# Prefetching the stored residual rows one step earlier into two SBUF buffers, with the output store moved inside the gate-spreading routine on the sync queue

A Trainium2 kernel in raw Bass, reviewed for correctness before it was run.

## The reference

~~~python
import numpy as np
import jax
import jax.numpy as jnp
def _softmax(x, axis=-1):
    return jax.nn.softmax(x, axis=axis)
def _gelu(x):
    return jax.nn.gelu(x, approximate=True)
def _silu(x):
    return jax.nn.silu(x)
def _sigmoid(x):
    return jax.nn.sigmoid(x)
def _layernorm(x, axis=-1, eps=1e-05):
    m = jnp.mean(x, axis=axis, keepdims=True)
    v = jnp.var(x, axis=axis, keepdims=True)
    return (x - m) / jnp.sqrt(v + eps)
def _scatter_add(tgt, idx, src, axis=0):
    return tgt.at[idx].add(src)
def _segment_sum(src, seg, n):
    return jax.ops.segment_sum(src, seg, n)
kernel_name = 'mk_vit_tower_d1_tok_img256_r4_f80869'
def setup_inputs(seed: int=0):
    np.random.seed(seed)
    _w = jnp.asarray
    def _rec_inputs():
        import jax
        import jax.numpy as jnp
        _rk = jax.random.key(seed)
        x = 7.22013e-05 + 1.00017 * jax.random.normal(jax.random.fold_in(_rk, 1), (16, 1, 224, 224), jnp.float32)
        return x
    x = _rec_inputs()
    def _L0_tok_setup():
        import jax, jax.numpy as jnp
        import numpy as np
        P = 8
        C = 1
        D = 64
        key = jax.random.key(seed)
        k1, k2, k3 = jax.random.split(key, 3)
        x = jax.random.normal(k1, (128, C, 64, 64), dtype=jnp.float32)
        patch_dim = P * P * C
        bound = 1.0 / np.sqrt(patch_dim)
        W = jax.random.uniform(k2, (D, patch_dim), dtype=jnp.float32, minval=-bound, maxval=bound)
        b = jax.random.uniform(k3, (D,), dtype=jnp.float32, minval=-bound, maxval=bound)
        return {'x': x, 'W': W, 'b': b}
    _L0_tok_all = _L0_tok_setup()
    _L0_tok_in = {k: v for k, v in _L0_tok_all.items() if k in ('W', 'b')}
    del _L0_tok_all
    def _L0_attn_setup():
        import jax, jax.numpy as jnp
        import numpy as np
        SEQ, BATCH, IN, HID = (512, 64, 64, 64)
        key = jax.random.key(seed)
        k1, k2, k3, k4, k5 = jax.random.split(key, 5)
        s = 1.0 / np.sqrt(HID)
        return {'x_in': jax.random.normal(k1, (SEQ, BATCH, IN), dtype=jnp.float32), 'W_ih': jax.random.uniform(k2, (HID, IN), jnp.float32, -s, s), 'W_hh': jax.random.uniform(k3, (HID, HID), jnp.float32, -s, s), 'b_ih': jax.random.uniform(k4, (HID,), jnp.float32, -s, s), 'b_hh': jax.random.uniform(k5, (HID,), jnp.float32, -s, s)}
    _L0_attn_all = _L0_attn_setup()
    _L0_attn_in = {k: v for k, v in _L0_attn_all.items() if k in ('W_ih', 'W_hh', 'b_ih', 'b_hh')}
    del _L0_attn_all
    def _L0_ffn_setup():
        import jax, jax.numpy as jnp
        import numpy as np
        B, S, H, F, E, K = (8, 1024, 64, 128, 16, 2)
        EPS = 1e-05
        key = jax.random.key(seed)
        ks = jax.random.split(key, 9)
        sc = 0.02
        return {'x': jax.random.normal(ks[0], (B, S, H), dtype=jnp.float32), 'gate_w': jax.random.normal(ks[1], (H, E), dtype=jnp.float32) * sc, 'gate_b': jnp.zeros((E,), dtype=jnp.float32), 'w1': jax.random.normal(ks[2], (E, H, F), dtype=jnp.float32) * sc, 'b1': jnp.zeros((E, F), dtype=jnp.float32), 'w2': jax.random.normal(ks[3], (E, F, H), dtype=jnp.float32) * sc, 'b2': jnp.zeros((E, H), dtype=jnp.float32), 'gamma': jnp.ones((H,), dtype=jnp.float32), 'beta': jnp.zeros((H,), dtype=jnp.float32)}
    _L0_ffn_all = _L0_ffn_setup()
    _L0_ffn_in = {k: v for k, v in _L0_ffn_all.items() if k in ('gate_w', 'gate_b', 'w1', 'b1', 'w2', 'b2', 'gamma', 'beta')}
    del _L0_ffn_all
    return {'x': x, 'L0_tok_W': _L0_tok_in['W'], 'L0_tok_b': _L0_tok_in['b'], 'L0_attn_W_ih': _L0_attn_in['W_ih'], 'L0_attn_W_hh': _L0_attn_in['W_hh'], 'L0_attn_b_ih': _L0_attn_in['b_ih'], 'L0_attn_b_hh': _L0_attn_in['b_hh'], 'L0_ffn_gate_w': _L0_ffn_in['gate_w'], 'L0_ffn_gate_b': _L0_ffn_in['gate_b'], 'L0_ffn_w1': _L0_ffn_in['w1'], 'L0_ffn_b1': _L0_ffn_in['b1'], 'L0_ffn_w2': _L0_ffn_in['w2'], 'L0_ffn_b2': _L0_ffn_in['b2'], 'L0_ffn_gamma': _L0_ffn_in['gamma'], 'L0_ffn_beta': _L0_ffn_in['beta']}
def reference(x, L0_tok_W, L0_tok_b, L0_attn_W_ih, L0_attn_W_hh, L0_attn_b_ih, L0_attn_b_hh, L0_ffn_gate_w, L0_ffn_gate_b, L0_ffn_w1, L0_ffn_b1, L0_ffn_w2, L0_ffn_b2, L0_ffn_gamma, L0_ffn_beta):
    import jax
    import jax.numpy as jnp
    def _L0_tok_ref(x, W, b):
        import jax, jax.numpy as jnp
        import numpy as np
        P = 8
        C = 1
        D = 64
        B, c, h, w = x.shape
        p = P
        xp = x.reshape(B, c, h // p, p, w // p, p)
        xp = jnp.transpose(xp, (0, 2, 4, 3, 5, 1))
        xp = xp.reshape(B, h // p * (w // p), p * p * c)
        return jnp.einsum('bnk,dk->bnd', xp, W) + b
    def _L0_attn_ref(x_in, W_ih, W_hh, b_ih, b_hh):
        import jax, jax.numpy as jnp
        import numpy as np
        SEQ, BATCH, IN, HID = (512, 64, 64, 64)
        xp = jnp.einsum('tbi,hi->tbh', x_in, W_ih) + b_ih + b_hh
        h0 = jnp.zeros((x_in.shape[1], W_hh.shape[0]), dtype=x_in.dtype)
        def step(h, xp_t):
            h_new = jnp.tanh(xp_t + h @ W_hh.T)
            return (h_new, h_new)
        _, hiddens = jax.lax.scan(step, h0, xp)
        return hiddens
    def _L0_ffn_ref(x, gate_w, gate_b, w1, b1, w2, b2, gamma, beta):
        import jax, jax.numpy as jnp
        import numpy as np
        B, S, H, F, E, K = (8, 1024, 64, 128, 16, 2)
        EPS = 1e-05
        gate_logits = x @ gate_w + gate_b
        topk_vals, topk_idx = jax.lax.top_k(gate_logits, K)
        topk_w = jax.nn.softmax(topk_vals, axis=-1)
        h = jax.nn.relu(jnp.einsum('bsh,ehf->bsef', x, w1) + b1)
        expert_out = jnp.einsum('bsef,efh->bseh', h, w2) + b2
        sel = jnp.take_along_axis(expert_out, topk_idx[:, :, :, None], axis=2)
        moe = jnp.sum(topk_w[..., None] * sel, axis=2)
        y = x + moe
        mu = jnp.mean(y, axis=-1, keepdims=True)
        var = jnp.var(y, axis=-1, keepdims=True)
        return (y - mu) / jnp.sqrt(var + EPS) * gamma + beta
    h = _L0_tok_ref(x, L0_tok_W, L0_tok_b)
    h = h + _L0_attn_ref(_layernorm(h, axis=-1), L0_attn_W_ih, L0_attn_W_hh, L0_attn_b_ih, L0_attn_b_hh)
    h = h + _L0_ffn_ref(_layernorm(h, axis=-1), L0_ffn_gate_w, L0_ffn_gate_b, L0_ffn_w1, L0_ffn_b1, L0_ffn_w2, L0_ffn_b2, L0_ffn_gamma, L0_ffn_beta)
    return h
_drawn_inputs = setup_inputs
def setup_inputs(seed=0):
    import zlib
    import numpy as np
    out = dict(_drawn_inputs(seed))
    spreads = {'L0_ffn_gate_b': (0.0, 0.1),
     'L0_ffn_b1': (0.0, 0.8),
     'L0_ffn_b2': (0.0, 0.1),
     'L0_ffn_gamma': (1.0, 0.2),
     'L0_ffn_beta': (0.0, 0.1)}
    factors = {'L0_ffn_w1': 6.298, 'L0_ffn_w2': 4.721}
    for name, (base, spread) in spreads.items():
        noise = np.random.default_rng([zlib.crc32(name.encode()), seed]).standard_normal(out[name].shape)
        drawn = base * np.exp(spread * noise) if base else spread * noise
        out[name] = jnp.asarray(drawn.astype(out[name].dtype))
    for name, factor in factors.items():
        out[name] = (out[name] * factor).astype(out[name].dtype)
    return out
~~~

## The kernel before

This version passed the check below.

Parts that the change does not touch are left out, as marked.

~~~python
import concourse.bass as bass
from concourse import mybir
from contextlib import ExitStack
def vit_tower_kernel(nc, x_in, tok, cell_w, cell_b, gate_w, gate_b,
                     w1, b1, w2, b2, gamma, beta, out):
    f32 = mybir.dt.float32
    f32r = mybir.dt.float32r
    i32 = mybir.dt.int32
    ALU = mybir.AluOpType
    ACT = mybir.ActivationFunctionType
    X = mybir.AxisListType.X
    D = cell_w.shape[2]
    STEPS = out.shape[0]
    P = out.shape[1]
    TILES = out.shape[2]
    TOK = P * TILES
    HALF = TOK // 2
    E = w1.shape[1]
    Q = E // 2
    F = w1.shape[2]
    K_IN = tok.shape[1] - 1
    PAIRS = (TILES + 1) // 2
    EVEN = 2 * PAIRS
    FIRST = P * PAIRS
    REST = TOK - FIRST
    W = D + 1 + E
    EPS = 1e-5
    FAR = -1.0e30
    RING = 4
    LANES = 3
    PARTS = 4
    assert 2 * D == 128 and K_IN == D and PAIRS * W <= 512 and F == 128 and FIRST <= 512 and HALF <= 512 and EVEN * D <= 512
    assert Q % RING == 0 and (STEPS - 4) % 2 == 0
    gates_dram = nc.dram_tensor("gates_dram", (STEPS, E, EVEN * P), f32)
    h2_dram = nc.dram_tensor("h2_dram", (STEPS, P, TILES, W), f32)
    ctx = ExitStack()
    with ctx:
        def sb(name, shape, dt=f32):
            return ctx.enter_context(nc.sbuf_tensor(name, shape, dt))
        def ps(name, banks):
            return ctx.enter_context(nc.psum_tensor(name, [128, 512 * banks], f32))
        def sem(name):
            return ctx.enter_context(nc.semaphore(name))
        busy = sb("busy", [128, 512], f32r)
        tokt = sb("tokt", [D, K_IN + 1])
        tokw = sb("tokw", [2 * D, W])
        tokb = sb("tokb", [P, W])
        cell = sb("cell", [2 * D, 2, D])
        rbias = sb("rbias", [2 * D, 2])
        rb = sb("rb", [2 * D, 1])
        w1f = sb("w1f", [2 * D, E, F])
        w1hi = sb("w1hi", [2 * D, E, F], f32r)
        w1lo = sb("w1lo", [2 * D, E, F], f32r)
        gw = sb("gw", [D, E])
        b1c = sb("b1c", [F, E])
        w2s = sb("w2s", [F, E, D])
        w2sum = sb("w2sum", [F, E])
        b2f = sb("b2f", [2 * D, Q])
        b2c = sb("b2c", [2 * D, Q])
        gbias = sb("gbias", [P, E])
        gam = sb("gam", [P, D])
        bet = sb("bet", [P, D])
        ident = sb("ident", [128, 128])
        rank_i = sb("rank_i", [P, E], i32)
        rank = sb("rank", [P, E])
        nhalf = sb("nhalf", [P, TILES])
        fold = sb("fold", [2 * D, W])
        cen = sb("cen", [P, TILES, D])
        sq = sb("sq", [P, LANES, TILES, D + 1])
        var = sb("var", [P, LANES, TILES])
        inv_std = sb("inv_std", [P, LANES, TILES])
        xcur = [sb(f"xcur{i}", [2 * D, FIRST]) for i in range(2)]
        h1 = [sb(f"h1_{i}", [P, TILES, W]) for i in range(2)]
        xn1 = sb("xn1", [P, TILES, D])
        state = sb("state", [2 * D, 2, FIRST])
        h2 = sb("h2", [P, TILES, W])
        x2 = sb("x2", [P, TILES, D])
        x2hl = sb("x2hl", [P, TILES, 2, D], f32r)
        xt = [sb(f"xt{i}", [2 * D, TOK], f32r) for i in range(2)]
        lg = sb("lg", [P, TILES, E])
        hit = sb("hit", [P, TILES, E])
        best = [sb(f"best{i}", [P, TILES, E]) for i in range(2)]
        tv = sb("tv", [P, 9, TILES])
        gates = sb("gates", [P, EVEN, E])
        gt = sb("gt", [2 * E, FIRST])
        spread = [sb(f"spread{i}", [2 * D, Q, TOK]) for i in range(2)]
        hexp = [sb(f"hexp{i}", [F, TOK]) for i in range(RING)]
        prod = [sb(f"prod{i}", [2 * D, TOK]) for i in range(RING)]
        acc = [sb(f"acc{i}", [2 * D, TOK]) for i in range(2)]
        h2c = sb("h2c", [P, TILES, W])
        h2b = sb("h2b", [P, TILES, D])
        yn = sb("yn", [P, TILES, D])
        yo = sb("yo", [P, TILES, D])
        pZ = [ps(f"pZ{i}", 2) for i in range(2)]
        pO = ps("pO", 2)
        pA = ps("pA", 1)
        pB = ps("pB", 1)
        class Chain:
            def __init__(self, name, stages):
                self.sem, self.stages = sem(name), stages.split()
            def wait(self, eng, step, stage):
                eng.wait_ge(self.sem, step * len(self.stages) + self.stages.index(stage) + 1)
        EMBED = Chain("embed_stage", "square var rstd")
        TURN = Chain("turn_stage", "norm turned xn1t_odd xn1t")
        STATE = Chain("state_stage", "pre hid_odd hid hid_turned h2_even h2")
        MIX = Chain("mix_stage", "square var rstd x2 hi lo turned_a turned_b xt_a xt_b")
        GATE = Chain("gate_stage", "scaled biased max1 hit1 ranked1 first1 best1 without "
                                   "max2 hit2 ranked2 first2 best2 diff exp den p1 p2 g1 g2 gates turned gt")
        CLOSE = Chain("close_stage", "turned center_a center square var rstd")
        FINISH = Chain("finish_stage", "norm gamma out")
        LAST = Chain("last_close_stage", "turned center square var rstd norm out_a out_b")
        busy_set = sem("busy_set")
        embed_loaded = sem("embed_weights_loaded")
        cell_loaded = sem("cell_weights_loaded")
        gate_loaded = sem("w1_and_gate_weights_loaded")
        experts_loaded = sem("expert_weights_loaded")
        xload = [sem(f"x_loaded_{i}") for i in range(2)]
        consts = sem("constants_set")
        rb_set = sem("rb_set")
        rank_set = sem("rank_set")
        w1_high = sem("w1_high_parts")
        w1_low = sem("w1_low_parts")
        h1_biased = sem("h1_biased")
        tokb_made = sem("embed_bias_made")
        weights_made = sem("centred_weights_made")
        h1_made = sem("h1_made")
        h1_kept = sem("h1_kept")
        h2_stored = sem("h2_stored")
        h2_loaded = sem("h2_loaded")
        h2b_set = sem("h2b_set")
        gamma_applied = sem("last_gamma_applied")
        gt_stored = sem("gates_stored")
        first_spread = sem("first_pair_spread")
        spread_in = [sem(f"spread_loaded_{i}") for i in range(PARTS)]
        w2_summed = sem("w2_summed")
# ... lines 136 to 142 left out
        summed = sem("product_summed")
        stored = sem("out_stored")
        def halves(tensor):
            return tensor[:, :].rearrange("p (b c) -> p b c", b=2)[:, :, 0:HALF]
# ... lines 147 to 160 left out
        def over_d(ap):
            return ap.unsqueeze(2).to_broadcast([P, TILES, D])
        def over_e(ap):
            return ap.unsqueeze(2).to_broadcast([P, TILES, E])
        def over_tiles(ap, n):
            return ap.unsqueeze(1).to_broadcast([P, TILES, n])
        def known(value, bound):
            return isinstance(value, int) and value < bound
        def run(eng, body):
            body(0, 0, experts=True, gate=True, mix=True, embed=True)
            for t in range(1, STEPS - 3, 2):
                body(t, 1, experts=True, gate=True, mix=True, embed=True, close=True)
                body(t + 1, 0, experts=True, gate=True, mix=True, embed=True, close=True)
            body(STEPS - 3, 1, experts=True, gate=True, mix=True, close=True)
            body(STEPS - 2, 0, experts=True, gate=True, close=True)
            body(STEPS - 1, 1, experts=True, close=True)
        LAST_PARTS = (slice(0, PAIRS), slice(PAIRS, TILES))
        block = ctx.enter_context(nc.Block())
        embed_loads = [(gw[:, :], gate_w), (tokt[:, :], tok)]
        cell_loads = [(cell[:, :, :], cell_w), (rbias[:, :], cell_b)]
        gate_loads = [(w1f[0:D, :, :], w1), (w1f[D:2 * D, :, :], w1),
                      (gbias[:, :], gate_b.partition_broadcast(P))]
        expert_loads = [(b1c[:, :], b1), (w2s[:, :, :], w2), (b2f[:, :], b2),
                         (gam[:, :], gamma.partition_broadcast(P)), (bet[:, :], beta.partition_broadcast(P))]
        CELL_LOADED = 16 * len(cell_loads)
        GATE_LOADED = 16 * len(gate_loads)
        EXPERTS_LOADED = 16 * len(expert_loads)
        fills = [(fold[:, 0:D], -1.0 / D), (fold[:, D:D + 1], 1.0 / D),
                 (ident[:, :], 0.0), (sq[:, :, :, D:D + 1], EPS), (nhalf[:, :], -0.5), (state[:, :, :], 0.0),
                 (gates[:, :, :], 0.0)]
        FOLD_SET, EPS_SET, STATE_SET = 4, 6, 8
        RANK_SET, IDENT_SET = len(fills) + 3, len(fills) + 4
        @block.sync
        def _(sp):
            def load_x(s):
                if not known(s, 2):
                    sp.wait_ge(h1_made, s - 2 + 1)
                for k, (first, n) in enumerate(((0, FIRST), (FIRST, REST))):
                    sp.dma_start(xcur[s % 2][k * D:(k + 1) * D, 0:n],
                                 x_in[:, bass.ds(s * TOK + first, n)]).then_inc(xload[s % 2], 16)
            def keep_h2(s):
                STATE.wait(sp, s, "h2")
                sp.dma_start(h2_dram[bass.ds(s, 1), :, :, :].rearrange("s p i d -> (s p) i d"),
                             h2[:, :, :]).then_inc(h2_stored, 16)
            def fetch_h2(s):
                if not known(s, 1):
                    sp.wait_ge(h2b_set, 2 * s)
                sp.wait_ge(h2_stored, 16 * s + 16)
                sp.dma_start(h2c[:, :, :], h2_dram[bass.ds(s, 1), :, :, :].rearrange("s p i d -> (s p) i d"))\
                    .then_inc(h2_loaded, 16)
            def spread_gates(s, par):
                GATE.wait(sp, s, "gt")
                rows = gates_dram[bass.ds(s, 1), :, :].rearrange("s e (i c) -> (s e) i c", i=PAIRS)
                for k in range(2):
                    n = TILES // 2 + 1 - k
                    sp.dma_start(rows[:, 0:n, k * P:(k + 1) * P],
                                 gt[k * E:(k + 1) * E, 0:n * P].rearrange("e (i p) -> e i p", p=P))\
                        .then_inc(gt_stored, 16)
                sp.wait_ge(gt_stored, 32 * s + 32)
                if not known(s, 2):
                    sp.wait_ge(p_ready, (s - 1) * 2 * Q)
                pieces = [(part * (Q // PARTS), Q // PARTS, spread_in[part]) for part in range(PARTS)]
                if known(s, 1):
                    pieces[0:1] = [(0, 1, first_spread), (1, Q // PARTS - 1, spread_in[0])]
                for q0, n, landed in pieces:
                    for k in range(2):
                        src = gates_dram[bass.ds(s, 1), :, 0:TOK].rearrange("s (q k) n -> k s q n", k=2)[k]
                        sp.dma_start(spread[par][k * D:(k + 1) * D, q0:q0 + n, :],
                                     src[:, q0:q0 + n, :].to_broadcast([D, n, TOK])).then_inc(landed, 16)
            def store(s):
                FINISH.wait(sp, s, "out")
                sp.dma_start(out[bass.ds(s, 1), :, :, :].rearrange("s p i d -> (s p) i d"), yo[:, :, :])\
                    .then_inc(stored, 16)
            def body(t, par, experts=False, gate=False, mix=False, embed=False, close=False):
                if embed and known(t + 4, STEPS):
                    load_x(t + 4)
                if close and not known(t, 2):
                    fetch_h2(t - 2)
                if mix:
                    keep_h2(t + 2)
                if gate:
                    spread_gates(t + 1, 1 - par)
                if close and not known(t, 2):
                    store(t - 2)
                if known(STEPS - 1 - t, 1):
                    fetch_h2(t - 1)
                    fetch_h2(t)
                    store(t - 1)
            load_x(0)
            for dst, src in embed_loads:
                sp.dma_start(dst, src).then_inc(embed_loaded, 16)
            for dst, src in cell_loads:
                sp.dma_start(dst, src).then_inc(cell_loaded, 16)
            load_x(1)
            for dst, src in gate_loads:
                sp.dma_start(dst, src).then_inc(gate_loaded, 16)
            load_x(2)
            for dst, src in expert_loads:
                sp.dma_start(dst, src).then_inc(experts_loaded, 16)
            load_x(3)
            keep_h2(0)
            spread_gates(0, 0)
            keep_h2(1)
            run(sp, body)
            for stage, some in zip(("out_a", "out_b"), LAST_PARTS):
                LAST.wait(sp, 0, stage)
                sp.dma_start(out[STEPS - 1, :, some, :], yo[:, some, :]).then_inc(stored, 16)
            sp.wait_ge(stored, 16 * STEPS + 32)
        @block.gpsimd
        def _(pool):
            for k, (dst, value) in enumerate(fills[:2]):
                if k:
                    pool.wait_ge(consts, k)
                nc.gpsimd.memset(dst, value).then_inc(consts, 1)
            for k in range(2):
                pool.wait_ge(consts, 2 + k)
                rows = fold[k * D:(k + 1) * D, 0:D]
                nc.gpsimd.affine_select(out=rows, in_=rows, compare_op=ALU.not_equal, fill=1.0 - 1.0 / D,
                                        base=0, pattern=[[-1, D]], channel_multiplier=1).then_inc(consts, 1)
            for k, (dst, value) in enumerate(fills[2:]):
                pool.wait_ge(consts, FOLD_SET + k)
                nc.gpsimd.memset(dst, value).then_inc(consts, 1)
            pool.wait_ge(consts, RANK_SET - 1)
            nc.gpsimd.iota(rank_i[:, :], pattern=[[-1, E]], base=E, channel_multiplier=0).then_inc(consts, 1)
            pool.wait_ge(consts, RANK_SET)
            nc.gpsimd.affine_select(out=ident[:, :], in_=ident[:, :], compare_op=ALU.not_equal, fill=1.0,
                                    base=0, pattern=[[-1, 128]], channel_multiplier=1).then_inc(consts, 1)
            pool.wait_ge(consts, IDENT_SET)
            nc.gpsimd.memset(yo[:, :, :], 0.0).then_inc(stored, 16)
            def rstd(chain, s, lane):
                chain.wait(pool, s, "var")
                if chain is EMBED and not known(s, 1):
                    TURN.wait(pool, s - 1, "norm")
                nc.gpsimd.tensor_tensor(inv_std[:, lane, :], var[:, lane, :], nhalf[:, :], ALU.pow)\
                    .then_inc(chain.sem, 1)
            def bias_h1(s, par):
                pool.wait_ge(h1_kept, 2 * s + 2)
                nc.gpsimd.tensor_tensor(h1[par][:, :, :], h1[par][:, :, :], over_tiles(tokb[:, :], W), ALU.add)\
                    .then_inc(h1_biased, 1)
            def add_beta(s):
                pool.wait_ge(experts_loaded, EXPERTS_LOADED)
                pool.wait_ge(h2_loaded, 16 * s + 16)
                if not known(s, 1):
                    FINISH.wait(pool, s - 1, "out")
                nc.gpsimd.tensor_tensor(h2b[:, :, :], h2c[:, :, 0:D], over_tiles(bet[:, :], D), ALU.add)\
                    .then_inc(h2b_set, 1)
            def add_mean(s):
                pool.wait_ge(h2b_set, 2 * s + 1)
                nc.gpsimd.tensor_tensor(h2b[:, :, :], h2b[:, :, :], h2c[:, :, D:D + 1].to_broadcast([P, TILES, D]),
                                        ALU.add).then_inc(h2b_set, 1)
            def apply_gamma(s):
                FINISH.wait(pool, s, "norm")
                nc.gpsimd.tensor_tensor(yn[:, :, :], yn[:, :, :], over_tiles(gam[:, :], D), ALU.mult)\
                    .then_inc(FINISH.sem, 1)
            def close_out(s):
                FINISH.wait(pool, s, "gamma")
                pool.wait_ge(h2b_set, 2 * s + 2)
                pool.wait_ge(stored, 16 * s + 16)
                nc.gpsimd.tensor_tensor(yo[:, :, :], yn[:, :, :], h2b[:, :, :], ALU.add).then_inc(FINISH.sem, 1)
            def second_layer_begun(t, q):
                pool.wait_ge(y_ready, 2 * (t * Q + q) + 1)
            def last_body():
                t = STEPS - 1
                for s in (t - 2, t - 1):
                    rstd(CLOSE, s, 2)
                    add_beta(s)
                    add_mean(s)
                    apply_gamma(s)
                    close_out(s)
            def body(t, par, experts=False, gate=False, mix=False, embed=False, close=False):
                late = close and not known(t, 2)
                if known(STEPS - 1 - t, 1):
                    last_body()
                    return
                if late:
                    rstd(CLOSE, t - 2, 2)
                    second_layer_begun(t, 0)
                    add_beta(t - 2)
                    second_layer_begun(t, 1)
                    add_mean(t - 2)
                if embed:
                    if close:
                        second_layer_begun(t, 2)
                    bias_h1(t + 3, 1 - par)
                if late:
                    second_layer_begun(t, 3)
                    apply_gamma(t - 2)
                if embed:
                    rstd(EMBED, t + 3, 0)
                if late:
                    second_layer_begun(t, 4)
                    close_out(t - 2)
                if mix:
                    rstd(MIX, t + 2, 1)
# ... lines 355 to 362 left out
        def _(act):
# ... lines 364 to 387 left out
            def close_norm(s):
                CLOSE.wait(act, s, "rstd")
                if not known(s, 1):
                    FINISH.wait(act, s - 1, "out")
                for i in range(TILES):
                    last = nc.scalar.activation(yn[:, i, :], cen[:, i, :], ACT.Copy, scale=inv_std[:, 2, i:i + 1])
                last.then_inc(FINISH.sem, 1)
            def keep_xn1t(s):
                turned = xn1_turned_in(s)
# ... lines 397 to 460 left out
            def last_body():
                t = STEPS - 1
                for u in range(0, 4):
                    relu(t, u)
# ... lines 465 to 471 left out
                for u in range(12, 16):
                    relu(t, u)
            def body(t, par, experts=False, gate=False, mix=False, embed=False, close=False):
                if known(t, 1):
                    first_body()
                    return
                if known(STEPS - 1 - t, 1):
                    last_body()
                    return
# ... lines 481 to 539 left out
            run(act, body)
            FINISH.wait(act, STEPS - 2, "norm")
            LAST.wait(act, 0, "turned")
            nc.scalar.activation(cen[:, :, :], tiles_of(pA), ACT.Copy).then_inc(LAST.sem, 1)
            square(LAST, 0, "center", 2, cen[:, :, :])
        @block.vector
        def _(dve):
# ... lines 547 to 559 left out
            def keep_h1(s, par):
# ... lines 561 to 563 left out
                for some, n, fresh in zip(some_tiles, (PAIRS, TILES - PAIRS), embedded_in(s)):
                    nc.vector.tensor_tensor(h1[par][:, some, :], fresh, tokb[:, :].unsqueeze(1).to_broadcast([P, n, W]),
                                            ALU.add).then_inc(h1_kept, 1)
            def add_state(s, par):
# ... lines 568 to 572 left out
            def close_center(s):
                CLOSE.wait(dve, s, "turned")
                if not known(s, 1):
                    FINISH.wait(dve, s - 1, "norm")
                for bank, some, n in ((pA, slice(0, PAIRS), PAIRS), (pB, slice(PAIRS, TILES), TILES - PAIRS)):
                    nc.vector.tensor_reduce(cen[:, some, :], bank[0:P, 0:n * 2 * D].rearrange("p (i k d) -> p i d k", k=2, d=D),
# ... lines 579 to 588 left out
            def bias_logits(s):
# ... lines 590 to 592 left out
                GATE.wait(dve, s, "scaled")
                nc.vector.tensor_tensor(lg[:, :, :], lg[:, :, :], over_tiles(gbias[:, :], E), ALU.add)\
                    .then_inc(GATE.sem, 1)
            def find(s, k):
# ... lines 597 to 601 left out
                GATE.wait(dve, s, f"hit{k + 1}")
                nc.vector.tensor_tensor(hit[:, :, :], hit[:, :, :], over_tiles(rank[:, :], E), ALU.mult)\
                    .then_inc(GATE.sem, 1)
                GATE.wait(dve, s, f"ranked{k + 1}")
# ... lines 606 to 682 left out
            def last_body():
                t, par = STEPS - 1, (STEPS - 1) % 2
                norm_var(CLOSE, t - 2, 2)
                add(t - 1, 5, 1 - par)
# ... lines 687 to 704 left out
                product(t, 7, par)
            def body(t, par, experts=False, gate=False, mix=False, embed=False, close=False):
                g, s, a = t + 1, t + 2, t + 3
                if known(t, 1):
                    first_body()
                    return
                if known(STEPS - 1 - t, 1):
                    last_body()
                    return
# ... lines 714 to 748 left out
                if mix:
                    low_part(s)
                product(t, 7, par)
            nc.vector.memset(busy[:, :].bitcast(f32), 0.0).then_inc(busy_set, 1)
            dve.wait_ge(weights_made, 3)
            nc.vector.tensor_copy(tokb[:, :], pA[0:P, 0:W]).then_inc(tokb_made, 1)
            dve.wait_ge(tokb_made, 1)
            keep_h1(0, 0)
            dve.wait_ge(consts, EPS_SET)
            norm_var(EMBED, 0, 0)
            dve.wait_ge(cell_loaded, CELL_LOADED)
            nc.vector.tensor_tensor(rb[:, :], rbias[:, 0:1], rbias[:, 1:2], ALU.add).then_inc(rb_set, 1)
            scale_h1(0, 0)
            dve.wait_ge(gate_loaded, GATE_LOADED)
            dve.wait_ge(consts, RANK_SET)
            nc.vector.tensor_copy(rank[:, :], rank_i[:, :]).then_inc(rank_set, 1)
            w1_low_part(0)
            keep_h1(1, 1)
            w1_low_part(1)
            norm_var(EMBED, 1, 0)
            add_state(0, 0)
            norm_var(MIX, 0, 1)
            scale_h1(1, 1)
            norm_scale(MIX, 0, 1, x2[:, :, :], h2[:, :, 0:D])
            dve.wait_ge(rank_set, 1)
            bias_logits(0)
            find_first(0)
            find_second(0)
            low_part(0)
            gate_weights(0)
            keep_h1(2, 0)
            dve.wait_ge(experts_loaded, EXPERTS_LOADED)
            nc.vector.tensor_reduce(w2sum[:, :], w2s[:, :, :], X, ALU.add).then_inc(w2_summed, 1)
            dve.wait_ge(w2_summed, 1)
            nc.vector.scalar_tensor_tensor(out=w2s[:, :, :], in0=w2sum[:, :].unsqueeze(2).to_broadcast([F, E, D]),
                                           scalar=-1.0 / D, in1=w2s[:, :, :], op0=ALU.mult, op1=ALU.add)\
                .then_inc(w2_centred, 1)
            norm_var(EMBED, 2, 0)
            add_state(1, 1)
            norm_var(MIX, 1, 1)
            scale_h1(2, 0)
            run(dve, body)
            last = STEPS - 1
            FINISH.wait(dve, last - 1, "out")
            dve.wait_ge(h2_loaded, 16 * STEPS)
            nc.vector.tensor_tensor(h2b[:, :, :], h2c[:, :, 0:D], over_tiles(bet[:, :], D), ALU.add).then_inc(h2b_set, 1)
            dve.wait_ge(h2b_set, 2 * last + 1)
            nc.vector.tensor_tensor(h2b[:, :, :], h2b[:, :, :], h2c[:, :, D:D + 1].to_broadcast([P, TILES, D]), ALU.add)\
                .then_inc(h2b_set, 1)
            norm_var(LAST, 0, 2)
            nc.vector.tensor_tensor(yn[:, :, :], cen[:, :, :], over_tiles(gam[:, :], D), ALU.mult).then_inc(gamma_applied, 1)
            dve.wait_ge(gamma_applied, 1)
            norm_scale(LAST, 0, 2, yn[:, :, :], yn[:, :, :])
            LAST.wait(dve, 0, "norm")
            dve.wait_ge(h2b_set, 2 * last + 2)
            dve.wait_ge(stored, 16 * STEPS)
            for some in LAST_PARTS:
                nc.vector.tensor_tensor(yo[:, some, :], yn[:, some, :], h2b[:, some, :], ALU.add).then_inc(LAST.sem, 1)
        @block.tensor
        def _(pe):
            def keep_busy(n):
                for _ in range(n):
                    nc.tensor.matmul(pO[:, 512:1024], busy[:, 0:128], busy[:, :], start=True, stop=True)
            pe.wait_ge(busy_set, 1)
            keep_busy(6)
            pe.wait_ge(embed_loaded, 16 * len(embed_loads))
            pe.wait_ge(consts, FOLD_SET)
            for k in range(2):
                last = nc.tensor.matmul(pA[k * D:(k + 1) * D, 0:E], fold[0:D, 0:D], gw[:, :], start=True, stop=True)
            last.then_inc(weights_made, 1)
            pe.wait_ge(weights_made, 2)
            nc.tensor.matmul(pA[0:P, 0:W], tokt[:, K_IN:K_IN + 1].to_broadcast([D, P]), fold[0:D, :],
                             start=True, stop=True)
            for k in range(2):
                last = nc.tensor.matmul(pB[k * D:(k + 1) * D, 0:W], tokt[:, 0:K_IN], fold[0:D, :],
                                        start=True, stop=True)
            last.then_inc(weights_made, 1)
            pe.wait_ge(weights_made, 4)
            pe.wait_ge(tokb_made, 1)
            def embed_in(s):
                pe.wait_ge(xload[s % 2], 32 * (s // 2) + 32)
                if known(s, 3) and not known(s, 2):
                    TURN.wait(pe, s - 1, "xn1t")
                if not known(s, 3):
                    MIX.wait(pe, s - 2, "xt_b")
                for i in range(TILES):
                    rows = slice((i % 2) * D, (i % 2 + 1) * D)
                    last = nc.tensor.matmul(embedded_in(s)[i % 2][:, i // 2, :],
                                            xcur[s % 2][rows, (i // 2) * P:(i // 2 + 1) * P], tokw[rows, :],
                                            start=True, stop=True)
                last.then_inc(h1_made, 1)
            def embed_turn(s, embed=False):
                TURN.wait(pe, s, "norm")
                if known(s, 3) and not known(s, 2):
                    STATE.wait(pe, s - 1, "h2")
                if not known(s, 3):
# ... lines 845 to 847 left out
                for i in range(PAIRS):
                    n = min(2, TILES - 2 * i)
                    last = nc.tensor.transpose(xn1_turned_in(s)[0:n * D, i * P:(i + 1) * P],
                                               xn1[:, 2 * i:2 * i + n, :].rearrange("p a d -> p (a d)"),
                                               ident[0:P, 0:P])
                last.then_inc(TURN.sem, 1)
            def recur(s):
                TURN.wait(pe, s, "xn1t")
                if known(s, 2) and not known(s, 1):
                    STATE.wait(pe, s - 1, "h2")
                nc.tensor.matmul(pA[D:2 * D, 0:FIRST], cell[:, 0, :], state[:, 0, :], start=True, stop=True)
                nc.tensor.matmul(pA[0:D, 0:REST], cell[:, 1, :], state[:, 1, 0:REST], start=True, stop=True)\
                    .then_inc(STATE.sem, 1)
            def hidden_turn(s):
# ... lines 862 to 866 left out
                for i in range(TILES):
                    rows = slice(D, 2 * D) if i % 2 == 0 else slice(0, D)
                    last = nc.tensor.matmul(wide[i % 2][:, i // 2, :],
                                            state[rows, i % 2, (i // 2) * P:(i // 2 + 1) * P], fold[rows, :],
                                            start=True, stop=True)
                last.then_inc(STATE.sem, 1)
            def x2_turn(s):
                MIX.wait(pe, s, "lo")
# ... lines 875 to 880 left out
                for bank, first, end in ((pA, 0, PAIRS), (pB, PAIRS, TILES)):
                    for i in range(first, end):
                        last = nc.tensor.transpose(bank[:, (i - first) * P:(i - first + 1) * P],
                                                   x2hl[:, i, :, :].bitcast(f32).rearrange("p a d -> p (a d)"),
                                                   ident[0:P, 0:P])
                    last.then_inc(MIX.sem, 1)
            def gates_turn(s, embed):
                GATE.wait(pe, s, "gates")
                if known(s, 1):
                    pe.wait_ge(b2_centred, 1)
                else:
                    MIX.wait(pe, s, "xt_b")
                if embed and not known(s, 1):
                    pe.wait_ge(h1_kept, 2 * (s + 2) + 2)
                for i in range(PAIRS):
                    last = nc.tensor.transpose(gates_turned_in(s)[0:2 * E, i * P:(i + 1) * P],
                                               gates[:, 2 * i:2 * i + 2, :].rearrange("p a e -> p (a e)"),
                                               ident[0:P, 0:P])
                last.then_inc(GATE.sem, 1)
            def first_layer(t, e, par):
                n = t * E + e
                if e == 0:
                    MIX.wait(pe, t, "xt_b")
                if known(n, 1):
                    pe.wait_ge(w1_low, 2)
                    pe.wait_ge(h1_kept, 2 * 1 + 2)
                if known(n, 2) and not known(n, 1):
                    pe.wait_ge(h1_kept, 2 * 2 + 2)
                for b in range(2):
                    if not known(n, 2):
                        pe.wait_ge(h_ready, 2 * (n - 2) + b + 1)
                    for k, w in enumerate((w1hi, w1lo)):
                        last = nc.tensor.matmul(halves(pZ[e % 2])[:, b, :], w[:, e, :],
                                                xt[par][:, b * HALF:(b + 1) * HALF], start=(k == 0), stop=(k == 1))
                    last.then_inc(z_ready, 1)
            def second_layer(t, q):
                n = t * Q + q
# ... lines 918 to 921 left out
                for b in range(2):
# ... lines 923 to 925 left out
                    for k in range(2):
                        e = 2 * q + k
                        last = nc.tensor.matmul(halves(pO)[k * D:(k + 1) * D, b, :], w2s[:, e, :],
                                                hexp[e % RING][:, b * HALF:(b + 1) * HALF], start=True, stop=True)
                    last.then_inc(y_ready, 1)
            def sum_turn(s, par, gate=False, mix=False):
                pe.wait_ge(summed, s * Q + Q)
                if gate:
# ... lines 934 to 938 left out
                for bank, first, end in ((pA, 0, PAIRS), (pB, PAIRS, TILES)):
                    for i in range(first, end):
                        last = nc.tensor.transpose(bank[0:P, (i - first) * 2 * D:(i - first + 1) * 2 * D],
                                                   acc[par][:, i * P:(i + 1) * P], ident[:, :])
                last.then_inc(CLOSE.sem, 1)
            def last_sum_turn(s, par):
                n = s * Q + Q - 1
                pe.wait_ge(summed, n)
                CLOSE.wait(pe, s - 1, "center")
                for i in range(TILES):
                    nc.tensor.matmul(tiles_of(pA)[:, i, :], acc[par][:, i * P:(i + 1) * P], fold[:, 0:D],
                                     start=(i == 0), stop=False)
                pe.wait_ge(p_ready, 2 * n + 2)
                for i in range(TILES):
                    last = nc.tensor.matmul(tiles_of(pA)[:, i, :], prod[(Q - 1) % RING][:, i * P:(i + 1) * P],
                                            fold[:, 0:D], start=False, stop=(i == TILES - 1))
                last.then_inc(LAST.sem, 1)
            def first_layers(t, u, par):
                first_layer(t, u, par)
# ... lines 958 to 982 left out
            def last_body():
                t, par = STEPS - 1, (STEPS - 1) % 2
                for k in range(4):
                    first_layers(t, 4 * k, par)
# ... lines 987 to 990 left out
                    second_layer(t, 2 * k + 1)
            def body(t, par, experts=False, gate=False, mix=False, embed=False, close=False):
                if known(t, 1):
                    first_body()
                    return
                if known(STEPS - 1 - t, 1):
                    last_body()
                    return
# ... lines 999 to 1042 left out
            for k in range(2):
                rows = slice(k * D, (k + 1) * D)
                last = nc.tensor.matmul(pO[rows, 0:Q], fold[rows, 0:D], b2f[rows, :], start=True, stop=True)
            last.then_inc(b2_turned, 1)
            keep_busy(3)
            x2_turn(0)
# ... lines 1049 to 1052 left out
            run(pe, body)
            last_sum_turn(STEPS - 1, (STEPS - 1) % 2)
def kernel(**inputs):
    import numpy as np
# ... lines 1057 to 1071 left out
    arrays = {
        "x_in": x, "tok": np.concatenate([a("tok_W"), a("tok_b")[:, None]], 1),
        "cell_w": np.stack([np.concatenate([w_ih, w_hh]), np.concatenate([w_hh, w_ih])], 1),
        "cell_b": np.tile(np.stack([a("attn_b_ih"), a("attn_b_hh")], 1), (2, 1)),
# ... lines 1076 to 1079 left out
    arrays = {k: np.ascontiguousarray(v) for k, v in arrays.items()}
    nc = bacc.Bacc("TRN2", target_bir_lowering=False, num_devices=1)
    args = [nc.dram_tensor(k, v.shape, mb.dt.from_np(v.dtype), kind="ExternalInput").ap() for k, v in arrays.items()]
    out = nc.dram_tensor("out", (steps, p, tiles, d), mb.dt.float32, kind="ExternalOutput").ap()
# ... lines 1084 to 1087 left out
~~~

## The change

The residual rows `h2`, parked in DRAM by `keep_h2`, are needed again when a step is closed two bodies later. The change gives `h2c` two buffers chosen by `s % 2`, so `fetch_h2(t - 1)` can be issued one body before its reader and the load is off the critical path. The output store of step `t - 2` moves between the write of the gates to DRAM and the wait for that write, so the sync queue uses the time it would spend on the round trip. The tail of the last body is rearranged so that every step is still fetched and stored exactly once.

~~~diff
--- before.py
+++ after.py
@@ -86,9 +86,9 @@
         spread = [sb(f"spread{i}", [2 * D, Q, TOK]) for i in range(2)]
         hexp = [sb(f"hexp{i}", [F, TOK]) for i in range(RING)]
         prod = [sb(f"prod{i}", [2 * D, TOK]) for i in range(RING)]
         acc = [sb(f"acc{i}", [2 * D, TOK]) for i in range(2)]
-        h2c = sb("h2c", [P, TILES, W])
+        h2c = [sb(f"h2c{i}", [P, TILES, W]) for i in range(2)]
         h2b = sb("h2b", [P, TILES, D])
         yn = sb("yn", [P, TILES, D])
         yo = sb("yo", [P, TILES, D])
         pZ = [ps(f"pZ{i}", 2) for i in range(2)]
@@ -202,21 +202,27 @@
                 STATE.wait(sp, s, "h2")
                 sp.dma_start(h2_dram[bass.ds(s, 1), :, :, :].rearrange("s p i d -> (s p) i d"),
                              h2[:, :, :]).then_inc(h2_stored, 16)
             def fetch_h2(s):
-                if not known(s, 1):
-                    sp.wait_ge(h2b_set, 2 * s)
+                if not known(s, 2):
+                    sp.wait_ge(h2b_set, 2 * (s - 1))
                 sp.wait_ge(h2_stored, 16 * s + 16)
-                sp.dma_start(h2c[:, :, :], h2_dram[bass.ds(s, 1), :, :, :].rearrange("s p i d -> (s p) i d"))\
+                sp.dma_start(h2c[s % 2][:, :, :], h2_dram[bass.ds(s, 1), :, :, :].rearrange("s p i d -> (s p) i d"))\
                     .then_inc(h2_loaded, 16)
-            def spread_gates(s, par):
+            def store(s):
+                FINISH.wait(sp, s, "out")
+                sp.dma_start(out[bass.ds(s, 1), :, :, :].rearrange("s p i d -> (s p) i d"), yo[:, :, :])\
+                    .then_inc(stored, 16)
+            def spread_gates(s, par, late=False):
                 GATE.wait(sp, s, "gt")
                 rows = gates_dram[bass.ds(s, 1), :, :].rearrange("s e (i c) -> (s e) i c", i=PAIRS)
                 for k in range(2):
                     n = TILES // 2 + 1 - k
                     sp.dma_start(rows[:, 0:n, k * P:(k + 1) * P],
                                  gt[k * E:(k + 1) * E, 0:n * P].rearrange("e (i p) -> e i p", p=P))\
                         .then_inc(gt_stored, 16)
+                if late:
+                    store(s - 3)
                 sp.wait_ge(gt_stored, 32 * s + 32)
                 if not known(s, 2):
                     sp.wait_ge(p_ready, (s - 1) * 2 * Q)
                 pieces = [(part * (Q // PARTS), Q // PARTS, spread_in[part]) for part in range(PARTS)]
@@ -226,25 +232,19 @@
                     for k in range(2):
                         src = gates_dram[bass.ds(s, 1), :, 0:TOK].rearrange("s (q k) n -> k s q n", k=2)[k]
                         sp.dma_start(spread[par][k * D:(k + 1) * D, q0:q0 + n, :],
                                      src[:, q0:q0 + n, :].to_broadcast([D, n, TOK])).then_inc(landed, 16)
-            def store(s):
-                FINISH.wait(sp, s, "out")
-                sp.dma_start(out[bass.ds(s, 1), :, :, :].rearrange("s p i d -> (s p) i d"), yo[:, :, :])\
-                    .then_inc(stored, 16)
             def body(t, par, experts=False, gate=False, mix=False, embed=False, close=False):
                 if embed and known(t + 4, STEPS):
                     load_x(t + 4)
-                if close and not known(t, 2):
-                    fetch_h2(t - 2)
+                if close:
+                    fetch_h2(t - 1)
                 if mix:
                     keep_h2(t + 2)
                 if gate:
-                    spread_gates(t + 1, 1 - par)
-                if close and not known(t, 2):
+                    spread_gates(t + 1, 1 - par, close and not known(t, 2))
+                if known(STEPS - 1 - t, 1):
                     store(t - 2)
-                if known(STEPS - 1 - t, 1):
-                    fetch_h2(t - 1)
                     fetch_h2(t)
                     store(t - 1)
             load_x(0)
             for dst, src in embed_loads:
@@ -301,13 +301,13 @@
                 pool.wait_ge(experts_loaded, EXPERTS_LOADED)
                 pool.wait_ge(h2_loaded, 16 * s + 16)
                 if not known(s, 1):
                     FINISH.wait(pool, s - 1, "out")
-                nc.gpsimd.tensor_tensor(h2b[:, :, :], h2c[:, :, 0:D], over_tiles(bet[:, :], D), ALU.add)\
+                nc.gpsimd.tensor_tensor(h2b[:, :, :], h2c[s % 2][:, :, 0:D], over_tiles(bet[:, :], D), ALU.add)\
                     .then_inc(h2b_set, 1)
             def add_mean(s):
                 pool.wait_ge(h2b_set, 2 * s + 1)
-                nc.gpsimd.tensor_tensor(h2b[:, :, :], h2b[:, :, :], h2c[:, :, D:D + 1].to_broadcast([P, TILES, D]),
+                nc.gpsimd.tensor_tensor(h2b[:, :, :], h2b[:, :, :], h2c[s % 2][:, :, D:D + 1].to_broadcast([P, TILES, D]),
                                         ALU.add).then_inc(h2b_set, 1)
             def apply_gamma(s):
                 FINISH.wait(pool, s, "norm")
                 nc.gpsimd.tensor_tensor(yn[:, :, :], yn[:, :, :], over_tiles(gam[:, :], D), ALU.mult)\
@@ -790,11 +790,11 @@
             run(dve, body)
             last = STEPS - 1
             FINISH.wait(dve, last - 1, "out")
             dve.wait_ge(h2_loaded, 16 * STEPS)
-            nc.vector.tensor_tensor(h2b[:, :, :], h2c[:, :, 0:D], over_tiles(bet[:, :], D), ALU.add).then_inc(h2b_set, 1)
+            nc.vector.tensor_tensor(h2b[:, :, :], h2c[last % 2][:, :, 0:D], over_tiles(bet[:, :], D), ALU.add).then_inc(h2b_set, 1)
             dve.wait_ge(h2b_set, 2 * last + 1)
-            nc.vector.tensor_tensor(h2b[:, :, :], h2b[:, :, :], h2c[:, :, D:D + 1].to_broadcast([P, TILES, D]), ALU.add)\
+            nc.vector.tensor_tensor(h2b[:, :, :], h2b[:, :, :], h2c[last % 2][:, :, D:D + 1].to_broadcast([P, TILES, D]), ALU.add)\
                 .then_inc(h2b_set, 1)
             norm_var(LAST, 0, 2)
             nc.vector.tensor_tensor(yn[:, :, :], cen[:, :, :], over_tiles(gam[:, :], D), ALU.mult).then_inc(gamma_applied, 1)
             dve.wait_ge(gamma_applied, 1)
~~~

## The check

The check is the build for the chip, then a run in the instruction-level simulator with its race detector on. The run must end, and the outputs must be finite and agree with the reference within bounds. The ways it can end:

A. it passes
B. a data race: two accesses to the same memory (SBUF, PSUM or DRAM) that nothing orders, a PSUM bank conflict among them
C. a semaphore race: a wait that different increments can meet, or an increment or clear that is not ordered with a wait and can change what the wait sees
D. deadlock or hang: instructions wait on each other for ever, whether the build finds the cycle, the simulator stops, or the run times out
E. NaN or inf turns up in an output or on the way
F. wrong values: finite, but they differ from the reference by more than the check allows
G. a read of memory that was never written or still holds another tile's data, or an access out of bounds
H. the build refuses the kernel: no space, an operand or instruction that the hardware rules do not allow, or a check of the builder such as low-precision accumulation
I. the chip stops the program with an error

## The review, before the run

**`h2c` as memory.** The only writer is `fetch_h2(s)`. The readers are the pool's `add_beta(s)` and `add_mean(s)`, and the vector engine for the last step.
- Buffer `s % 2` was last used by step s-2. `h2b_set` rises by two per step, so `sp.wait_ge(h2b_set, 2 * (s - 1))` means both reads of step s-2 are over. Reuse is safe.
- Steps 0 and 1 have no earlier reader.
- The indices agree: `h2c[s % 2]` in the pool and `h2c[last % 2]` at the end.

**Counts.** `if close: fetch_h2(t - 1)` runs for t = 1..STEPS-1 and fetches 0..STEPS-2. The last body adds `fetch_h2(t)`, so the total is 16*STEPS, which the vector engine awaits. Stores 0..STEPS-4 come from `spread_gates` with `late`, for t = 2..STEPS-2. The last body issues STEPS-3 and STEPS-2. With the memset's 16 and the two final halves, `stored` ends at 16*STEPS + 32, as awaited.

**Deadlock.** In body t, `store(t - 2)` now precedes the spread of step t+1.
- `close_out(t - 2)` follows `second_layer_begun(t, 4)`. That work uses the spread of step t, issued one body earlier, and the rows of step t-2, also fetched one body earlier.
- It needs `stored` through step t-3, which is already issued.
- In the last body, `fetch_h2(STEPS-1)` waits for `h2b_set` of step STEPS-3, and the pool reaches that without this fetch.

No cycle found.

**DRAM rows.** `fetch_h2(s)` still waits for `h2_stored` at 16*s + 16. `h2` is a single buffer, so its refill should wait for the previous store and keep those increments in sequence; the lines of `add_state` that would show this are left out.

**Space, shapes, numerics.** The second `h2c` adds 7*81*4 = 2268 bytes per partition if TILES is 7. The total is roughly 165 KB, which fits. The arithmetic is unchanged, and no PSUM access moves.

**`h2_loaded` as a counter (least trusted).** There are two buffers now but still one semaphore. The old `wait_ge(h2b_set, 2 * s)` did two jobs. It protected the buffer, and it also proved that step s-1 had been read, so its load had fully counted before the next load was issued. The new wait proves this only for step s-2.

With numbers: SP issues `fetch_h2(0)` in body 1 and `fetch_h2(1)` in body 2. The second is under `known(s, 2)`, so it has no `h2b_set` wait. The pool's `add_beta(0)`, in pool body 2, does `pool.wait_ge(h2_loaded, 16 * s + 16)`, which is 16. Nothing on SP between the two fetches waits for `h2_loaded`:
- `keep_h2(3)` waits for STATE.
- `spread_gates(2, ...)` in body 1 waits for GATE, `gt_stored` and `p_ready`.
- `load_x` waits for `h1_made`.

None of these depends on `add_beta(0)`, which only comes in pool body 2. `fetch_h2(1)` is therefore not ordered after the wait for 16.

Where no SP wait between `fetch_h2(t - 1)` and `fetch_h2(t)` shows that the first has landed, the two are unordered, while the wait at 16*t sits between their increments. The Trainium skill's DMA page says completion is not FIFO per issuing engine, and that two transfers in flight on one semaphore can satisfy a wait before the first has landed; it asks for one semaphore per slot in flight. The same file follows that rule elsewhere: `xload` has one semaphore per parity, and `first_spread` is split from `spread_in[0]`.

In simulated time the earlier load should land long before the later one is issued, so wrong values or NaN are unlikely. A detector working from ordering rather than timing should reject the wait. The remaining doubt is whether it treats transfers of one queue as ordered. Two semaphores chosen by `s % 2`, with 16*(s // 2) + 16 as the awaited value, would close the hole.

Chances: A 21%, B 6%, C 68%, D 2%, E 0.5%, F 1%, G 0.5%, H 0.5%, I 0.5%.

Forecast: C.

## The result

The version failed with a semaphore race.

~~~text
SemaphoreRace: Pool (I-830) waits for semaphore $126 h2_loaded >= 240, which can be met by SP (I-418) (incremented it to 240) and also by SP (I-423) (incremented it to 256): on hardware the wait may pass after either.
~~~

## The repair

A later version passed the same check. Against the failing version:

~~~diff
--- before.py
+++ after.py
@@ -120,19 +120,19 @@
         rank_set = sem("rank_set")
         w1_high = sem("w1_high_parts")
         w1_low = sem("w1_low_parts")
         h1_biased = sem("h1_biased")
         tokb_made = sem("embed_bias_made")
         weights_made = sem("centred_weights_made")
         h1_made = sem("h1_made")
         h1_kept = sem("h1_kept")
         h2_stored = sem("h2_stored")
-        h2_loaded = sem("h2_loaded")
+        h2_loaded = [sem(f"h2_loaded_{i}") for i in range(2)]
         h2b_set = sem("h2b_set")
         gamma_applied = sem("last_gamma_applied")
         gt_stored = sem("gates_stored")
         first_spread = sem("first_pair_spread")
         spread_in = [sem(f"spread_loaded_{i}") for i in range(PARTS)]
         w2_summed = sem("w2_summed")
         w2_centred = sem("w2_centred")
         b2_turned = sem("b2_centred_by_pe")
         b2_centred = sem("b2_centred")
@@ -201,19 +201,19 @@
             def keep_h2(s):
                 STATE.wait(sp, s, "h2")
                 sp.dma_start(h2_dram[bass.ds(s, 1), :, :, :].rearrange("s p i d -> (s p) i d"),
                              h2[:, :, :]).then_inc(h2_stored, 16)
             def fetch_h2(s):
                 if not known(s, 2):
                     sp.wait_ge(h2b_set, 2 * (s - 1))
                 sp.wait_ge(h2_stored, 16 * s + 16)
                 sp.dma_start(h2c[s % 2][:, :, :], h2_dram[bass.ds(s, 1), :, :, :].rearrange("s p i d -> (s p) i d"))\
-                    .then_inc(h2_loaded, 16)
+                    .then_inc(h2_loaded[s % 2], 16)
             def store(s):
                 FINISH.wait(sp, s, "out")
                 sp.dma_start(out[bass.ds(s, 1), :, :, :].rearrange("s p i d -> (s p) i d"), yo[:, :, :])\
                     .then_inc(stored, 16)
             def spread_gates(s, par, late=False):
                 GATE.wait(sp, s, "gt")
                 rows = gates_dram[bass.ds(s, 1), :, :].rearrange("s e (i c) -> (s e) i c", i=PAIRS)
                 for k in range(2):
                     n = TILES // 2 + 1 - k
@@ -293,19 +293,19 @@
                     TURN.wait(pool, s - 1, "norm")
                 nc.gpsimd.tensor_tensor(inv_std[:, lane, :], var[:, lane, :], nhalf[:, :], ALU.pow)\
                     .then_inc(chain.sem, 1)
             def bias_h1(s, par):
                 pool.wait_ge(h1_kept, 2 * s + 2)
                 nc.gpsimd.tensor_tensor(h1[par][:, :, :], h1[par][:, :, :], over_tiles(tokb[:, :], W), ALU.add)\
                     .then_inc(h1_biased, 1)
             def add_beta(s):
                 pool.wait_ge(experts_loaded, EXPERTS_LOADED)
-                pool.wait_ge(h2_loaded, 16 * s + 16)
+                pool.wait_ge(h2_loaded[s % 2], 16 * (s // 2) + 16)
                 if not known(s, 1):
                     FINISH.wait(pool, s - 1, "out")
                 nc.gpsimd.tensor_tensor(h2b[:, :, :], h2c[s % 2][:, :, 0:D], over_tiles(bet[:, :], D), ALU.add)\
                     .then_inc(h2b_set, 1)
             def add_mean(s):
                 pool.wait_ge(h2b_set, 2 * s + 1)
                 nc.gpsimd.tensor_tensor(h2b[:, :, :], h2b[:, :, :], h2c[s % 2][:, :, D:D + 1].to_broadcast([P, TILES, D]),
                                         ALU.add).then_inc(h2b_set, 1)
             def apply_gamma(s):
@@ -784,19 +784,19 @@
                                            scalar=-1.0 / D, in1=w2s[:, :, :], op0=ALU.mult, op1=ALU.add)\
                 .then_inc(w2_centred, 1)
             norm_var(EMBED, 2, 0)
             add_state(1, 1)
             norm_var(MIX, 1, 1)
             scale_h1(2, 0)
             run(dve, body)
             last = STEPS - 1
             FINISH.wait(dve, last - 1, "out")
-            dve.wait_ge(h2_loaded, 16 * STEPS)
+            dve.wait_ge(h2_loaded[last % 2], 16 * (last // 2) + 16)
             nc.vector.tensor_tensor(h2b[:, :, :], h2c[last % 2][:, :, 0:D], over_tiles(bet[:, :], D), ALU.add).then_inc(h2b_set, 1)
             dve.wait_ge(h2b_set, 2 * last + 1)
             nc.vector.tensor_tensor(h2b[:, :, :], h2b[:, :, :], h2c[last % 2][:, :, D:D + 1].to_broadcast([P, TILES, D]), ALU.add)\
                 .then_inc(h2b_set, 1)
             norm_var(LAST, 0, 2)
             nc.vector.tensor_tensor(yn[:, :, :], cen[:, :, :], over_tiles(gam[:, :], D), ALU.mult).then_inc(gamma_applied, 1)
             dve.wait_ge(gamma_applied, 1)
             norm_scale(LAST, 0, 2, yn[:, :, :], yn[:, :, :])
             LAST.wait(dve, 0, "norm")
~~~

## Why

**The fault.** The change gives `h2c` two buffers but leaves one counter, `h2_loaded`, for both. It also relaxes the wait that kept the loads one at a time. Before, `fetch_h2(s)` began with `sp.wait_ge(h2b_set, 2 * s)`. The pool reaches that value only after `add_mean(s - 1)`, so its wait for load s-1 was already over when load s was issued. The new line, `sp.wait_ge(h2b_set, 2 * (s - 1))`, proves this only for step s-2. That is enough for the buffer. It is not enough for the counter, which `add_beta` reads with `pool.wait_ge(h2_loaded, 16 * s + 16)`.

**The message in numbers.** 240 = 16*14 + 16, so the waiter is `add_beta(14)`. Each fetch adds 16, so the increment to 240 belongs to the fifteenth, `fetch_h2(14)`, and the one to 256 to the sixteenth, `fetch_h2(15)`. The reference scans over 16 images, so STEPS is 16 and both fetches sit in SP's last body, t = 15.

**The order of events.**
- SP's last body issues `fetch_h2(t - 1)`, which is step 14. It then runs `store(t - 2)`, which waits for FINISH "out" of step 13, and then `fetch_h2(t)`, which is step 15.
- That fetch waits for `h2b_set` at 28, which is `add_mean(13)`, and for `h2_stored` at 256.
- The pool's `last_body` runs `close_out(13)` and then `add_beta(14)`, whose wait for 240 is the reported one.

So the fetch of step 15 and the wait for step 14 both follow `close_out(13)`, and nothing shown orders one against the other. The counter may go to 256 before the pool passes its wait. The old condition for step 15 was `h2b_set` at 30, which is `add_mean(14)`, a pool instruction after that very wait.

**The repair.** `h2_loaded` becomes two semaphores. `fetch_h2` increments `h2_loaded[s % 2]` and `add_beta` waits for `16 * (s // 2) + 16`. For step 14 that is 128 on semaphore 0, which receives exactly eight loads (steps 0, 2, ..., 14). The fetch of step 15 now counts on semaphore 1 and cannot meet the wait.

In general the next increment of the same semaphore is `fetch_h2(s + 2)`. It waits for `h2b_set` at 2*(s + 1), which is `add_mean(s)`, after the wait of `add_beta(s)`. The existing buffer guard therefore orders the counter as well. This is a cure, because the awaited value can now be made only of the loads it stands for. The prefetch distance is unchanged.

The vector engine's wait becomes `16 * (last // 2) + 16`, again 128, on semaphore 1. Its old form, `16 * STEPS`, needed every load and was not the reported fault. It had to change because the name is now a list. Every line of the repair belongs to this one cure.

**Not settled.** The message names one pair. By the printed lines, earlier neighbours such as steps 0 and 1 have a `spread_gates` with its wait on `gt_stored` between their fetches, and steps 14 and 15 have none. The report does not say whether the tool found those ordered or simply named this pair only.

## On a chip

It could do harm: the Trainium skill's DMA page says that with two transfers in flight on one semaphore, a wait can pass before the earlier one has fully landed, and `add_beta(14)` would then read rows of step 12 still in `h2c[0]`. By the code this needs `fetch_h2(14)` to be unfinished when `fetch_h2(15)` is issued behind `store(13)`, so it may be rare; no chip run is shown.

## The review in hindsight

The forecast was right, and for the right reason. The deciding step was to ask what the old guard had done besides protect the buffer: "The old `wait_ge(h2b_set, 2 * s)` did two jobs." From there it saw that the new wait proves the reading of step s-2 only, while the pool's wait at 16*s + 16 lies between the increments of two neighbouring loads. The cure it named, two semaphores chosen by `s % 2` with 16*(s // 2) + 16 awaited, is the one the later version uses.

The worked example was steps 0 and 1, while the tool named steps 14 and 15. In the last body the race is plain, because `fetch_h2(t - 1)`, `store(t - 2)` and `fetch_h2(t)` stand in one SP body and the pool's wait follows the same `close_out(13)` that releases the second fetch. The review walked that body for deadlock and for counts, but did not put the pool's wait for 240 beside the second fetch. The general sentence about `fetch_h2(t - 1)` and `fetch_h2(t)` still covers it.

## What to carry to other kernels

When a buffer is doubled and its reuse guard is moved back by one trip, check each completion semaphore as well as the memory. The old guard may also have been what kept a later increment from meeting an earlier wait. Give each slot in flight its own semaphore, as the Trainium skill's DMA page asks, and confirm that the next increment of that semaphore comes only after the wait on the previous one, or that the previous load had fully counted before the next load was issued. Look at the closing body too, where loads of two trips may be issued close together.
